# A change to a kernel

A Trainium2 kernel in raw Bass. Each change is traced through the code before it is run; then its result is given, and at the end why.

## The inputs

The reference program's inputs, by name, type and shape:

~~~text
L0_attn_x: float32 [32, 256, 128]
L0_attn_qkv_w: float32 [128, 384]
L0_attn_qkv_b: float32 [384]
L0_attn_rq_w: float32 [128, 32]
L0_attn_rq_b: float32 [32]
L0_attn_rkv_w: float32 [128, 64]
L0_attn_rkv_b: float32 [64]
L0_attn_rout_w: float32 [32, 128]
L0_attn_rout_b: float32 [128]
L0_attn_out_w: float32 [128, 128]
L0_attn_out_b: float32 [128]
L0_attn_gl_w: float32 [8, 1]
L0_attn_gr_w: float32 [8, 1]
L0_ffn_weight: float32 [128, 128]
L0_ffn_ln_gamma: float32 [128]
L0_ffn_ln_beta: float32 [128]
L1_attn_W_qkv: float32 [128, 384]
L1_attn_b_qkv: float32 [384]
L1_attn_W_out: float32 [128, 128]
L1_attn_b_out: float32 [128]
L1_attn_w_sur: float32 [128]
L1_attn_b_sur: float32 []
L1_attn_threshold: float32 []
L1_ffn_w1_w: float32 [512, 128]
L1_ffn_w1_s: float32 [512]
L1_ffn_w2_w: float32 [512, 128]
L1_ffn_w2_s: float32 [512]
L1_ffn_h1_w: float32 [512, 512]
L1_ffn_h1_s: float32 [512]
L1_ffn_h2_w: float32 [512, 512]
L1_ffn_h2_s: float32 [512]
L1_ffn_w3_w: float32 [128, 512]
L1_ffn_w3_s: float32 [128]
~~~

## The kernel

This version passes the check below. Parts that the changes do not touch are left out, as marked.

~~~python
from contextlib import ExitStack
import numpy as np
import concourse.bass as bass
from concourse import mybir
F32 = mybir.dt.float32
BF16 = mybir.dt.bfloat16
I32 = mybir.dt.int32
ALU = mybir.AluOpType
ACT = mybir.ActivationFunctionType
AX_X = mybir.AxisListType.X
P = 128
NB, T, D = 32, 256, 128
BLK = T // P
H, HD = 16, 8
HP = H // 2
NLAT, LH, LD = 64, 4, 32
POOL = T // NLAT
HID = 512
HC = HID // P
BANK = 512
# ... lines 21 to 23 left out
BIG = 1e30
SCALE = float(1.0 / np.sqrt(HD))
LN_EPS, FFN_LN_EPS, FFN_EPS, QB = 1e-5, 1e-3, 1e-5, 128.0
MIN_COSH = float(np.float32(1.0 + 1e-7))
PRE = 8
PRE_CHUNKS = NB * T // (P * PRE)
SCOLS = H * T + H * P
UNIT = 2 * BANK
UNITS = SCOLS // UNIT
def shape_constants():
    bf = np.dtype("bfloat16")
    q, k = np.arange(P)[:, None], np.arange(P)[None, :]
    c = {}
    c["ident"] = np.eye(P, dtype=np.float32)
    c["ident_bf"] = np.eye(P, dtype=bf)
    own = (k < q)
    first = own | ((q == 0) & (k == 0))
    prev = (k >= q) & (k >= 1)
    neg = lambda ok: np.where(ok, 0.0, -BIG)
# ... lines 43 to 49 stand in the diff
        chunk = (b * P + q) // POOL
        blocks.append(np.tile(neg((lat < chunk) | ((chunk == 0) & (lat == 0))), (1, LH)))
    c["winl"] = np.concatenate(blocks, 1).astype(bf)
    ok = (np.arange(P)[:, None] % NLAT) < np.arange(T)[None, :] // POOL
    c["winl_t"] = neg(ok).astype(bf)
    sel = np.zeros((P, H + LH // 2, P), np.float32)
    for h in range(H):
        sel[h, h, :] = 1
        sel[MLO + h, h, :] = 1
    for p in range(LH // 2):
        for e in range(2):
            sel[H + 2 * p + e, H + p, e * NLAT:(e + 1) * NLAT] = 1
            sel[MLO + H + 2 * p + e, H + p, e * NLAT:(e + 1) * NLAT] = 1
    c["sel"] = sel.astype(bf)
    rows = np.arange(P)[:, None, None] // NLAT
    heads = 2 * np.arange(LH // 2)[None, :, None] + rows
    c["lat_cols"] = (heads == (np.arange(LD) // (LD // LH))[None, None, :]).astype(np.float32)
    ones = np.zeros((P, LH // 2, 2 * LD), np.float32)
    ones[:, :, LD:LD + LH] = heads == np.arange(LH)[None, None, :]
    c["lat_ones"] = ones
    c["lat_rows"] = (np.arange(LD)[:, None] // (LD // LH) == np.arange(LH)[None, :]).astype(np.float32)
# ... lines 71 to 77 left out
    def __init__(self, sem, per=1, step=1, start=0):
        self.sem, self.per, self.step, self.start = sem, per, step, start
    def at(self, s, n=None):
        n = self.per if n is None else n
        each = self.per * self.step
        return s.t * each + (n * self.step + self.start - s.lag * each)
# ... lines 84 to 97 left out
        self.first, self.middle, self.last, self.end, self.out = (Sequence(t, LAG[n]) if n in phase.stages else None for n in LAG)
# ... lines 99 to 102 left out
class Buffer:
    def __init__(self, ap, uses, full, free):
        self.ap, self.uses, self.full, self.free = ap, uses, full, free
    def use(self, run, name):
        before = 0
# ... lines 108 to 113 left out
def nth(n, units):
    return sum((k in units) == (n in units) for k in range(n + 1))
class Use:
    def __init__(self, buffer, count):
        self.ap, self.full, self.free, self.count = buffer.ap, buffer.full, buffer.free, count
    def wait_free(self, pe):
        pe.wait_ge(self.free, self.count + 1)
    def wait_full(self, eng):
        eng.wait_ge(self.full, self.count + 1)
# ... lines 123 to 127 left out
def build(nc, A, out):
    ctx = ExitStack()
    with ctx:
        def sb(name, shape, dt=F32):
            return ctx.enter_context(nc.sbuf_tensor(name, list(shape), dt))
        def sem(name):
            return ctx.enter_context(nc.semaphore(name))
        ahead = []
        def sig(name, per=1, step=1, start=0):
            s = Signal(sem(name), per, step, start)
            if start:
                ahead.append(s)
# ... lines 140 to 146 stand in the diff
        w_qkv0, b_qk0, b_v0 = sb("w_qkv0", [P, 3 * D]), sb("b_qk0", [P, 2]), sb("b_v0", [P, D])
        w_rq, b_rq = sb("w_rq", [P, LD]), sb("b_rq", [LD, 1])
        w_rkv, b_rk, b_rv = sb("w_rkv", [P, 2 * LD]), sb("b_rk", [LD, 1]), sb("b_rv", [P, LD])
        w_rout, b_rout = sb("w_rout", [LD, D]), sb("b_rout", [P, D])
        w_out0, b_out0 = sb("w_out0", [P, D]), sb("b_out0", [P, D])
        gate_l, gate_r = sb("gate_l", [P, HD]), sb("gate_r", [P, HD])
        w_qs = sb("w_qs", [P, D])
        gam_col, bet_col = sb("gam_col", [P, 1]), sb("bet_col", [P, 1])
        w_qkv1, b_qk1, b_v1 = sb("w_qkv1", [P, 3 * D]), sb("b_qk1", [P, 2 * D]), sb("b_v1", [P, D])
# ... lines 156 to 158 left out
        h1t, h2t = sb("h1t", [P, HC, HID]), sb("h2t", [P, HC, HID])
# ... lines 160 to 170 left out
        def borrow(chunk_shape):
            nonlocal borrowed
            size = PRE_CHUNKS * int(np.prod(chunk_shape))
# ... lines 174 to 229 left out
        gated = zc[:, (UNITS - 1) * UNIT:UNITS * UNIT].rearrange("p (c t) -> p c t", c=HC)
        prob1 = zs
        y1 = local
        hid1, hid2, hid3 = (sb(n, [P, HC, T]) for n in ("hid1", "hid2", "hid3"))
        xatt, xold = sb("xatt", [P, BLK, D]), sb("xold", [P, BLK, D])
        scr = nc.dram_tensor("scr", [2, 2, P, len(SLOTS), T], BF16, kind="Internal").ap()
        pu = ctx.enter_context(nc.psum_tensor("pu", [P, 2, UNIT], F32))
        pav = ctx.enter_context(nc.psum_tensor("pav", [P, 2 * BANK], F32))
        pm = ctx.enter_context(nc.psum_tensor("pm", [P, 2, BANK], F32))
        F, M, L, E, O = "first", "middle", "last", "end", "out"
        MAX, MIN, EXP, COSH, SUB = ([f"{n}{u}" for u in range(UNITS)] for n in ("max", "min", "exp", "cosh", "sub"))
        uses = lambda stage, names: [(stage, n) for n in names]
        PAIRS = [use for u in range(UNITS) for use in ((M, EXP[u]), (L, COSH[u]))]
        UNIT_USES = [uses(M, MAX[0::2]) + uses(L, MIN[0::2]) + PAIRS[0::3] + uses(L, SUB[0::3]),
# ... lines 244 to 250 stand in the diff
        def buffer(name, ap, users):
            one = Buffer(ap, users, sem(name + "_full"), sig(name + "_free", start=1).sem)
            return {n: one for _, n in users}
        score_banks = buffer("unit0", pu[:, 0, :], UNIT_USES[0]) | buffer("unit1", pu[:, 1, :], UNIT_USES[1]) | buffer("av", pav[:, :], AV_USES)
        misc_banks = buffer("misc0", pm[:, 0, :], MISC_USES[0]) | buffer("misc1", pm[:, 1, :], MISC_USES[1])
        unit = avuse = lambda run, n: score_banks[n].use(run, n)
        misc = lambda run, n: misc_banks[n].use(run, n)
        loads = []
        consts_in, passed = sem("consts_in"), sem("passed")
# ... lines 260 to 277 left out
        masked0 = sig("masked0", UNITS + 1)
# ... lines 279 to 286 left out
        sqrt_done, ln_done, exp1_done, masked1 = (sig(n, UNITS) for n in ("sqrt_done", "ln_done", "exp1_done", "masked1"))
        SQUARED_BY_POOL, SUMMED_BY_POOL, SQUARED_LOG_BY_POOL = (1, 4), (4, 5), (2, 3, 5)
        sum_done = [sig("sum_done_dve", UNITS - len(SUMMED_BY_POOL)), sig("sum_done_pool", len(SUMMED_BY_POOL))]
        squared = [sig("squared_act", UNITS - len(SQUARED_BY_POOL)), sig("squared_pool", len(SQUARED_BY_POOL))]
        hid2_ready, hid3_ready, xold_ready = sig("hid2_ready"), sig("hid3_ready"), sig("xold_ready")
        sq_done = [sig("sq_done_act", UNITS - len(SQUARED_LOG_BY_POOL)), sig("sq_done_pool", len(SQUARED_LOG_BY_POOL))]
        sil_ready, hid1_ready = sig("sil_ready"), sig("hid1_ready")
        out_done = sig("out_done", 1, 16, start=1)
        dve_link = {F: sig("dve_first", DVE_LINKS[F]), M: sig("dve_middle", DVE_LINKS[M]), L: sig("dve_last", DVE_LINKS[L]), E: sig("dve_end", DVE_LINKS[E])}
        act_link = {M: sig("act_middle", 2), L: sig("act_last", 1)}
        pool_link = {F: sig("pool_first", 5)}
# ... lines 298 to 308 left out
        def links_of(eng, counters, run):
            seqs = {F: run.first, M: run.middle, L: run.last, E: run.end, O: run.out}
# ... lines 311 to 315 left out
                if phase.trips == 1:
                    iteration(Run(phase, phase.t0))
                else:
                    with eng.Fori(phase.t0, phase.t0 + phase.trips) as t:
                        iteration(Run(phase, t))
        block = ctx.enter_context(nc.Block())
        def row(ap, n=P):
            return ap.rearrange("(o n) -> o n", o=1).to_broadcast([n, ap.shape[0]])
# ... lines 324 to 330 stand in the diff
            (w_qkv0[:], A["L0_attn_qkv_w"]), (b_qk0[:], A["b_qk0_cols"]),
            (b_v0[:], row(A["L0_attn_qkv_b"][2 * D:3 * D])), (w_rq[:], A["L0_attn_rq_w"]), (b_rq[:], col(A["L0_attn_rq_b"])),
            (w_rkv[:], A["L0_attn_rkv_w"]), (b_rk[:], col(A["L0_attn_rkv_b"][0:LD])), (b_rv[:], row(A["L0_attn_rkv_b"][LD:2 * LD])),
            (w_rout[:], A["L0_attn_rout_w"]), (b_rout[:], row(A["L0_attn_rout_b"])), (w_out0[:], A["L0_attn_out_w"]),
            (b_out0[:], row(A["L0_attn_out_b"])), (gate_l[:], row(A["L0_attn_gl_w"].rearrange("a o -> (a o)"))),
            (gate_r[:], row(A["L0_attn_gr_w"].rearrange("a o -> (a o)"))), (w_tern, A["L0_ffn_weight"]),
            (gam_row, row(A["L0_ffn_ln_gamma"])), (bet_row, row(A["L0_ffn_ln_beta"])),
            (gam_col[:], col(A["L0_ffn_ln_gamma"])), (bet_col[:], col(A["L0_ffn_ln_beta"])),
# ... lines 339 to 341 left out
            (w1t[:], A["w1t"]), (w2t[:], A["w2t"]), (h1t[:], A["h1t"].rearrange("(c p) n -> p c n", p=P)),
# ... lines 343 to 351 left out
        def _(sp):
# ... lines 353 to 362 left out
            def stack(layer, s, run):
                sp.wait_ge(stacked[layer].sem, stacked[layer].at(s, 0))
                apart(sp)
                sp.wait_ge(parts_ready[layer].sem, parts_ready[layer].at(s))
                apart(sp)
                for side, cols in enumerate((slice(0, T), slice(T, 2 * T))):
                    for part in range(3):
                        slots = [n for n, pair in enumerate(SLOTS) if pair[side] == part]
                        step = slots[1] - slots[0]
                        sp.dma_start(scr[layer, side, :, slots[0]:slots[-1] + 1:step, :],
                                     bc(parts[:, part:part + 1, cols], [P, len(slots), T])).then_inc(scr_written[layer].sem, 16)
                sp.wait_ge(scr_written[layer].sem, scr_written[layer].at(s))
                apart(sp)
                if layer == 0 and run.middle is not None:
                    unit(run, f"exp{UNITS - 1}").wait_full(sp)
                    apart(sp)
                if layer == 1 and run.last is not None:
                    unit(run, f"cosh{UNITS - 1}").wait_full(sp)
                    apart(sp)
                half = P // 2
                for e in range(2):
                    sp.dma_start(q_st[layer][e * half:(e + 1) * half, :, e, :],
                                 scr[layer, 0].rearrange("(p e d) s t -> e (d s) p t", e=2, d=HD)[e]).then_inc(stacked[layer].sem, 16)
                sp.dma_start(k_st[layer][:], scr[layer, 1].rearrange("(p r) s t -> (r s) p t", p=HP)).then_inc(stacked[layer].sem, 16)
            def load_x(i):
                sp.dma_start(x[:], x_seq[bass.ds(i, 1)].rearrange("o p k d -> p (o k) d")).then_inc(x_in.sem, 16)
            def iteration(run):
# ... lines 390 to 392 left out
                if o:
                    misc(run, "yffn").wait_drained(sp)
# ... lines 395 to 409 left out
        def _(dve):
# ... lines 411 to 466 left out
            lim = float(np.float32(QB - FFN_EPS)) / QB
# ... lines 468 to 480 left out
            def moments(dst_st, dst_mv, dst_ve, src, eps, ready, link):
                for k in range(BLK):
                    last = V.bn_stats(dst_st[:, k, :], src[:, k, :])
# ... lines 484 to 488 left out
            def normed(dst, src, mvs, rstd, ready, s):
                dve.wait_ge(ready.sem, ready.at(s))
                for k in range(BLK):
                    last = V.tensor_scalar(dst[:, k, :], src[:, k, :], mvs[:, k, 0:1], rstd[:, k:k + 1], ALU.subtract, ALU.mult)
                return last
            def split1(m, link):
                dve.wait_ge(hi_ready[1].sem, hi_ready[1].at(m))
                link(V.tensor_tensor(resid[:], qk_t[:], parts[:, 0, :], ALU.subtract))
                link(V.tensor_copy(parts[:, 1, :], resid[:]))
                V.tensor_tensor(parts[:, 2, :], resid[:], parts[:, 1, :], ALU.subtract).then_inc(parts_ready[1].sem, 1)
            def head_norm(layer, use, dst, link, extra=None):
# ... lines 500 to 519 left out
            def latent_projections(run, f):
                u = misc(run, "rqkv")
# ... lines 522 to 527 left out
                V.tensor_tensor(rk_m[:], bc(rk_t[:].unsqueeze(1), [LD, LH, NLAT]), bc(lat_rows[:].unsqueeze(2), [LD, LH, NLAT]), ALU.mult).then_inc(rk_ready.sem, 1)
                V.tensor_tensor(rv_st[:, :, 0:LD], bc(rv[:].unsqueeze(1), [P, LH // 2, LD]), lat_cols[:], ALU.mult).then_inc(rv_ready.sem, 1)
# ... lines 530 to 554 left out
            def remote_bias(run):
                u = misc(run, "rem")
# ... lines 557 to 570 left out
            def layer0_out(run, m):
                u = misc(run, "y0")
# ... lines 573 to 577 left out
            def importance(l, link):
                dve.wait_ge(xs1_ready.sem, xs1_ready.at(l))
                link(V.tensor_reduce(out=imp[:], in_=xs1, axis=AX_X, op=ALU.add))
                V.tensor_scalar(imp[:], imp[:], b_sur[:], None, ALU.add).then_inc(imp_ready.sem, 1)
# ... lines 582 to 595 left out
            def sinh_series(m, link):
# ... lines 597 to 599 left out
                coefficients = [1.0 / np.prod(np.arange(2, 2 * k + 2, dtype=np.float64)) for k in (5, 4, 3, 2, 1)]
# ... lines 601 to 604 left out
            def embedding(m, link):
                dve.wait_ge(exps_ready.sem, exps_ready.at(m))
                V.tensor_tensor(ctime[:], epos[:], eneg[:], ALU.add)
                link(V.tensor_tensor(sfac[:], epos[:], eneg[:], ALU.subtract))
                link(V.scalar_tensor_tensor(sfac[:], sfac[:], 0.5, rnom[:], ALU.mult, ALU.mult), apart)
                link(V.copy_predicated(sfac[:], small[:].bitcast(I32), poly[:]))
                link(V.tensor_tensor(sfac[:], sfac[:], ksign[:], ALU.mult))
                e3 = emb[:].rearrange("p k (h d) -> p (k h) d", d=HD)
                link(V.tensor_tensor(e3, u_qk[:].rearrange("p k (h d) -> p (k h) d", d=HD), bc(sfac[:].unsqueeze(2), [P, NV, HD]), ALU.mult))
                V.tensor_scalar(e3[:, :, 0:1], ctime[:].unsqueeze(2), 0.5, None, ALU.mult).then_inc(emb_ready.sem, 1)
# ... lines 615 to 619 left out
            def clamp_minima(run):
                unit(run, f"min{UNITS - 1}").wait_drained(dve)
                V.tensor_scalar(zmin[:], zmin[:], MIN_COSH, None, ALU.max).then_inc(zmin_ready.sem, 1)
            def clamp_cosh(run, n):
                u = unit(run, f"cosh{n}")
                u.wait_full(dve)
                if n == UNITS - 1:
# ... lines 627 to 631 left out
            def sum_cosh(l, n):
                c = slice(n * UNIT, (n + 1) * UNIT)
                dve.wait_ge(sqrt_done.sem, sqrt_done.at(l, n + 1))
                V.tensor_tensor(zc[:, c], zc[:, c], zs[:, c], ALU.add).then_inc(sum_done[0].sem, 1)
            def least_squares(l, link):
                dve.wait_ge(zln_ready.sem, zln_ready.at(l))
                z3 = zd[:].rearrange("p (k h) -> p k h", k=BLK)
                link(V.scalar_tensor_tensor(nmax[1][:], z3, -1.0, z3, ALU.mult, ALU.mult))
                link(V.tensor_copy(nmax2[1][:, :, 0:H], nmax[1][:]))
                V.tensor_tensor(nmax2[1][:, :, MLO:MLO + H], nmax[1][:], nmax2[1][:, :, 0:H], ALU.subtract).then_inc(nmax_ready[1].sem, 1)
            def shift(run, l, n):
# ... lines 643 to 645 left out
                u = unit(run, f"sub{n}")
# ... lines 647 to 661 left out
            def output(run, o):
                u = misc(run, "yffn")
                dve.wait_ge(xold_ready.sem, xold_ready.at(o))
                u.wait_full(dve)
                V.tensor_tensor(xold[:], u.ap[:, 0:T].rearrange("p (k d) -> p k d", k=BLK), xold[:], ALU.add).then_inc(u.free, 1)
            def iteration(run):
# ... lines 668 to 671 left out
                for n in range(UNITS):
                    if m:
                        heads_reduced(unit(run, f"max{n}"), n, nblocks, ALU.max, True)
                    if f and n == 1:
                        dve.wait_ge(x_in.sem, x_in.at(f))
                        moments(st, mv, ve, x, LN_EPS, var0, link[F])
                if m:
                    latent_maxima(run, m, link[M])
                for n in range(UNITS):
                    if l:
                        heads_reduced(unit(run, f"min{n}"), n, zblocks, ALU.min, False)
                    if e and n == 1:
                        head_norm(1, avuse(run, "avT1"), y1, link[E], spike)
# ... lines 685 to 688 left out
                if f:
                    pool_tokens(run, f, link[F])
                for n in range(UNITS):
                    if l:
                        clamp_cosh(run, n)
                    if m and n == 2:
                        latent_out(run)
                    if m and n == 4:
                        latent_norm(run, link[M])
                if m:
                    remote_bias(run)
                if f:
# ... lines 701 to 722 stand in the diff
                    moments(st1, mv1, ve1, x1, LN_EPS, var1, link[M])
                if l:
                    shift(run, l, 0)
                if m:
                    normed(xn1, x1, mv1, rs1, rstd1, m).then_inc(xn1_ready.sem, 1)
                if l:
                    shift(run, l, 1)
                if e:
                    hidden3(run, 1)
                if m:
# ... lines 733 to 748 stand in the diff
        @block.gpsimd
        def _(pool):
            G = nc.gpsimd
            RMAX, RADD = bass.bass_isa.ReduceOp.max, bass.bass_isa.ReduceOp.add
            pool.wait_ge(zeros_set, 2)
            pool.sem_inc(pre_scale, 2)
            STEPS = 6
            with pool.Fori(0, PRE_CHUNKS // 2) as c:
                for k in range(2):
# ... lines 758 to 782 left out
            def power(dst, src, var, done, s):
                pool.wait_ge(var.sem, var.at(s))
                G.tensor_tensor(dst[:], src[:], mhalf[:, 0:BLK], ALU.pow).then_inc(done.sem, 1)
# ... lines 786 to 804 left out
            def hidden1(l):
                pool.wait_ge(sil_ready.sem, sil_ready.at(l))
                G.tensor_tensor(hid1[:], hid1[:], gated, ALU.mult).then_inc(hid1_ready.sem, 1)
# ... lines 808 to 813 left out
            def clip_input(run, f):
                if run.middle:
                    misc(run, "y0").wait_drained(pool)
# ... lines 817 to 822 left out
            def window(run, n):
                unit(run, f"exp{n}").wait_drained(pool)
# ... lines 825 to 836 left out
            def window_edge(m):
                pool.wait_ge(masked0.sem, masked0.at(m, UNITS))
# ... lines 839 to 842 left out
            def gate_remote(run):
                misc(run, "rem").wait_drained(pool)
                G.tensor_tensor(d4(gr), d4(remote), bc(gate_r[:].unsqueeze(1), [P, BLK * H, HD]), ALU.mult).then_inc(gr_ready.sem, 1)
            def sum_cosh(l, n):
                c = slice(n * UNIT, (n + 1) * UNIT)
                pool.wait_ge(sqrt_done.sem, sqrt_done.at(l, n + 1))
                G.tensor_tensor(zc[:, c], zc[:, c], zs[:, c], ALU.add).then_inc(sum_done[1].sem, 1)
# ... lines 850 to 853 left out
            def square_cosh(run, l, n):
                c = slice(n * UNIT, (n + 1) * UNIT)
                unit(run, f"cosh{n}").wait_drained(pool)
                G.tensor_tensor(zs[:, c], zc[:, c], zc[:, c], ALU.mult).then_inc(squared[1].sem, 1)
# ... lines 858 to 864 left out
            def iteration(run):
# ... lines 866 to 871 left out
                if f:
                    power(rs, ve, var0, rstd0, f)
                    normed(f)
                    power_again(f, link[F])
                    normed_again(f)
                if l:
                    if e:
                        avuse(run, "av1").wait_full(pool)
                    apart(pool)
                    G.tensor_copy(v_st[1][:, :, :, 0:HD], v_new[:].rearrange("p k (h d) -> p k h d", d=HD)).then_inc(v1_ready.sem, 1)
                if l:
                    hidden1(l)
                if f:
                    split0(f, link[F])
# ... lines 886 to 896 stand in the diff
                    G.tensor_tensor(x1res[:], x1[:], bc(b_out1[:].unsqueeze(1), [P, BLK, D]), ALU.add).then_inc(x1res_ready.sem, 1)
                if l:
                    for n in SUMMED_BY_POOL:
                        sum_cosh(l, n)
                if m:
                    power(rs1, ve1, var1, rstd1, m)
                if l:
                    square(l, 2)
# ... lines 905 to 924 left out
        def _(act):
            S = nc.scalar
            for dst, src in loads:
                act.dma_start(dst, src).then_inc(consts_in, 16)
# ... lines 929 to 949 left out
            def hi_part(layer, other, s):
                if other:
                    act.wait_ge(scr_written[1 - layer].sem, scr_written[1 - layer].at(other))
                S.activation(parts[:, 0, :], qk_t[:], ACT.Copy).then_inc(hi_ready[layer].sem, 1)
# ... lines 954 to 962 left out
            def copied(u, dst, src):
                u.wait_full(act)
                S.activation(dst, src, ACT.Copy).then_inc(u.free, 1)
# ... lines 966 to 969 left out
            def weights0(run, n):
                u = unit(run, f"exp{n}")
# ... lines 972 to 979 left out
            def norm_exps(m, link):
                act.wait_ge(mink_ready.sem, mink_ready.at(m))
                link(S.activation(lnw[:], mink[:], ACT.Ln))
                S.activation(rnom[:], lnw[:], ACT.Exp, scale=-0.5)
                link(S.activation(nom[:], lnw[:], ACT.Exp, scale=0.5))
                S.activation(epos[:], nom[:], ACT.Exp)
                S.activation(eneg[:], nom[:], ACT.Exp, scale=-1.0).then_inc(exps_ready.sem, 1)
            def operands1(run, m):
                u = misc(run, "embT")
                u.wait_full(act)
                if run.first:
                    act.wait_ge(parts_ready[0].sem, parts_ready[0].at(run.first))
                S.activation(qk_t[:], u.ap, ACT.Copy).then_inc(u.free, 1)
                u.wait_drained(act)
                hi_part(1, run.first, m)
            def silu(run, l, c):
# ... lines 996 to 998 left out
                S.activation(hid1[:, c, :], u.ap[:, 0:T], ACT.Silu, scale=s1[:, c:c + 1]).then_inc(u.free, 1)
# ... lines 1000 to 1009 left out
            def gelu(layer, done):
                flat = layer[:].rearrange("p c t -> p (c t)")
                S.activation(flat, flat, ACT.Gelu).then_inc(done.sem, 1)
            def square_cosh(run, n):
                c = slice(n * UNIT, (n + 1) * UNIT)
                unit(run, f"cosh{n}").wait_drained(act)
                S.activation(zs[:, c], zc[:, c], ACT.Square).then_inc(squared[0].sem, 1)
# ... lines 1017 to 1020 left out
            def root(l, n):
                c = slice(n * UNIT, (n + 1) * UNIT)
                done = squared[n in SQUARED_BY_POOL]
                act.wait_ge(done.sem, done.at(l, nth(n, SQUARED_BY_POOL)))
                S.activation(zs[:, c], zs[:, c], ACT.Sqrt, bias=minus1[:]).then_inc(sqrt_done.sem, 1)
# ... lines 1026 to 1037 left out
            def weights1(run, n):
                c = slice(n * UNIT, (n + 1) * UNIT)
                unit(run, f"sub{n}").wait_drained(act)
                S.activation(prob1[:, c], zc[:, c], ACT.Exp, scale=-SCALE).then_inc(exp1_done.sem, 1)
            def iteration(run):
                f, m, l, e, o = run.first, run.middle, run.last, run.end, run.out
                link = links_of(act, act_link, run)
                if o:
                    misc(run.before(), "f3_0").wait_drained(act)
                    misc(run.before(), "f3_1").wait_drained(act)
                    gelu(hid3, hid3_ready)
# ... lines 1049 to 1071 left out
                if m:
                    latent_weights(run)
                for n in range(UNITS + 1):
                    if m and n < UNITS:
                        weights0(run, n)
                    if m and n == UNITS:
                        u = misc(run, "latT")
                        copied(u, lat_t[:], u.ap[0:LD, 0:T])
                    if l and n and n - 1 not in SQUARED_BY_POOL:
# ... lines 1081 to 1093 stand in the diff
                    importance_exp(l)
                if m:
                    gate_exp(m)
                if e:
                    hidden(run, "f3", 0, hid3, g2)
                if l:
                    u = misc(run, "mT1")
                    copied(u, m_t[1][:], u.ap.bitcast(BF16)[:, 0:T])
                if m:
                    u = misc(run, "mixT")
# ... lines 1104 to 1106 left out
                        log(l, n)
                        square_log(l, n)
                    log(l, 2)
                if m:
                    u = misc(run, "x1T")
                    copied(u, xn1_t[:], u.ap[:, 0:T])
                if l:
                    log(l, 3)
                    weights1(run, 0)
# ... lines 1116 to 1131 stand in the diff
                for one in link.values():
                    one.end()
            phases(act, iteration)
        @block.tensor
        def _(pe):
            PE = nc.tensor
            pe.wait_ge(weights_ready, 1)
            def scores_by_query(u, layer, n, masks):
                u.wait_free(pe)
                per = 4 if n < 2 else 2
                width = BANK // per
                q = slice(0, P) if n < 2 else slice(P, T)
                for b in range(2):
                    bank = u.ap[:, b * BANK:(b + 1) * BANK]
                    for s in range(per):
# ... lines 1147 to 1154 stand in the diff
            def scores_by_key(u, layer, n, scores, shifts):
                u.wait_free(pe)
                for b in range(2):
                    if n < 4:
                        pairs, keys, queries, width = [2 * n + b], slice(0, P), slice(0, T), 2 * T
                    else:
                        pairs, keys, queries, width = [4 * (n - 4) + 2 * b, 4 * (n - 4) + 2 * b + 1], slice(P, T), slice(P, T), 2 * P
                    products = []
                    for s, hp in enumerate(pairs):
                        o, w = b * BANK + s * width, width // 2
                        if scores:
                            products.append((u.ap[:, o:o + width], k_st[layer][:, hp, keys], q_st[layer][:, hp, :, queries]))
                        if shifts:
                            products += [(u.ap[:, o + e * w:o + (e + 1) * w], sel[:, 2 * hp + e, :], m_t[layer][:, queries]) for e in range(2)]
                    for k, (dst, a, b_) in enumerate(products):
                        last = PE.matmul(dst, a, b_, start=(k == 0), stop=(k == len(products) - 1))
                last.then_inc(u.full, 1)
            def attend(use, layer, prob, groups=range(4)):
                if 0 in groups:
                    use.wait_free(pe)
                for v in groups:
                    for g in range(4):
                        h = 4 * v + g
                        PE.matmul(use.ap[32 * g:32 * g + 32, v * T:(v + 1) * T], v_st[layer][:, 0, h, :], prob[:, h * T:(h + 1) * T], start=True, stop=False)
                    for g in range(4):
                        h = 4 * v + g
                        last = PE.matmul(use.ap[32 * g:32 * g + 32, v * T + P:(v + 1) * T], v_st[layer][:, 1, h, :],
                                         prob[:, H * T + h * P:H * T + (h + 1) * P], start=False, stop=True)
                if 3 in groups:
                    last.then_inc(use.full, 1)
            def attended_t(use_t, layer):
                use_t.wait_free(pe)
                for k in range(BLK):
                    for v in range(4):
                        last = PE.transpose(use_t.ap[:, k * BANK + v * P:k * BANK + (v + 1) * P], o_t[:, v, k * P:(k + 1) * P], ident[:])
                last.then_inc(use_t.full, 1)
            def transposed(u, srcs):
                u.wait_free(pe)
                for n, src in enumerate(srcs):
                    last = PE.transpose(u.ap[:, n * P:(n + 1) * P], src, ident[:])
                last.then_inc(u.full, 1)
            def maxima_t(u, layer, s):
                pe.wait_ge(nmax_ready[layer].sem, nmax_ready[layer].at(s))
                u.wait_free(pe)
                for k in range(BLK):
                    last = PE.transpose(u.ap.bitcast(BF16)[:, k * P:(k + 1) * P], nmax2[layer][:, k, :], ident_bf[:])
                last.then_inc(u.full, 1)
            def project0(run):
# ... lines 1203 to 1205 left out
                PE.matmul(u.ap[:, 0:T], w_qkv0[:, 0:D], xn_t[:], start=True, stop=True)
                PE.matmul(u.ap[:, T:2 * T], w_qkv0[:, D:2 * D], xn_t[:], start=True, stop=True).then_inc(u.full, 1)
            def project_latent(run, f):
                u = misc(run, "rqkv")
                u.wait_free(pe)
                pe.wait_ge(pooled_ready.sem, pooled_ready.at(f))
                PE.matmul(u.ap[0:LD, 0:T], w_rq[:], xn_t[:], start=True, stop=True)
                PE.matmul(u.ap[0:LD, T:T + NLAT], w_rkv[:, 0:LD], pooled[:, 0, :], start=True, stop=True)
                PE.matmul(u.ap[:, T + NLAT:T + NLAT + LD], pooled[:].rearrange("p a l -> p (a l)"), w_rkv[:, LD:2 * LD], start=True, stop=True).then_inc(u.full, 1)
            def project_values0(run):
                u = misc(run, "v")
                u.wait_free(pe)
                for k in range(BLK):
                    last = PE.matmul(u.ap[:, k * P:(k + 1) * P], xn_t[:, k * P:(k + 1) * P], w_qkv0[:, 2 * D:3 * D], start=True, stop=True)
                last.then_inc(u.full, 1)
            def latent_scores(run, m):
# ... lines 1222 to 1224 left out
                for k in range(BLK):
                    PE.matmul(u.ap[:, k * T:(k + 1) * T], rq_t[:, k * P:(k + 1) * P], rk_m[:].rearrange("p h l -> p (h l)"), start=(k == 0), stop=False)
                PE.matmul(u.ap, ident_bf[:], winl[:], start=False, stop=True).then_inc(u.full, 1)
            def latent_scores_t(run):
# ... lines 1229 to 1231 left out
                for p in range(LH // 2):
                    PE.matmul(u.ap[:, p * T:(p + 1) * T], rk_m[:, 2 * p:2 * p + 2, :].rearrange("p h l -> p (h l)"), rq_t[:], start=(p == 0), stop=False)
                    PE.matmul(u.ap[:, p * T:(p + 1) * T], sel[:, H + p, :], m_t[0][:], start=False, stop=False)
                    last = PE.matmul(u.ap[:, p * T:(p + 1) * T], ident_bf[:], winl_t[:], start=False, stop=(p == LH // 2 - 1))
                last.then_inc(u.full, 1)
            def latent_attend(run, m):
# ... lines 1238 to 1241 left out
                for p in range(LH // 2):
                    last = PE.matmul(u.ap[0:2 * LD, 0:T], rv_st[:, p, :], prob_l[:, p, :], start=(p == 0), stop=(p == LH // 2 - 1))
                last.then_inc(u.full, 1)
            def latent_tokens(run):
# ... lines 1246 to 1249 left out
                for k in range(BLK):
                    last = PE.transpose(u.ap[:, k * 2 * LD:(k + 1) * 2 * LD], lo_t[:, k * P:(k + 1) * P], ident[0:2 * LD, 0:2 * LD])
                last.then_inc(u.full, 1)
            def latent_back(run):
# ... lines 1254 to 1256 left out
                for k in range(BLK):
                    last = PE.transpose(u.ap[0:LD, k * P:(k + 1) * P], lat[:, k, :], ident[:])
                last.then_inc(u.full, 1)
            def latent_project(run):
                misc(run, "latT").wait_drained(pe)
                u = misc(run, "rem")
                u.wait_free(pe)
                for k in range(BLK):
                    last = PE.matmul(u.ap[:, k * D:(k + 1) * D], lat_t[:, k * P:(k + 1) * P], w_rout[:], start=True, stop=True)
                last.then_inc(u.full, 1)
            def mixed_t(run, m):
                pe.wait_ge(mixed_ready.sem, mixed_ready.at(m))
                transposed(misc(run, "mixT"), [mixed[:, 0, :], mixed[:, 1, :]])
            def layer0_out(run, m):
                misc(run, "mixT").wait_drained(pe)
                u = misc(run, "y0")
                u.wait_free(pe)
                pe.wait_ge(xq_ready.sem, xq_ready.at(m))
                for k in range(BLK):
                    c = slice(k * P, (k + 1) * P)
                    PE.matmul(u.ap[:, c], out_t[:, c], w_out0[:], start=True, stop=False)
                    last = PE.matmul(u.ap[:, c], xq_t[:, c], w_qs[:], start=False, stop=True)
                last.then_inc(u.full, 1)
            def project1(run, m):
                pe.wait_ge(xn1_ready.sem, xn1_ready.at(m))
                transposed(misc(run, "x1T"), [xn1[:, 0, :], xn1[:, 1, :]])
                misc(run, "x1T").wait_drained(pe)
                for k, name in enumerate(("qkv1a", "qkv1b")):
                    u = misc(run, name)
                    u.wait_free(pe)
                    PE.matmul(u.ap[:, 0:3 * D], xn1_t[:, k * P:(k + 1) * P], w_qkv1[:], start=True, stop=True).then_inc(u.full, 1)
            def feed1(run, c):
                u = misc(run, f"f1_{c}")
                u.wait_free(pe)
# ... lines 1291 to 1304 stand in the diff
                for k in range(BLK):
                    c = slice(k * P, (k + 1) * P)
                    for n in range(HC):
                        last = PE.matmul(u.ap[:, c], hid3[:, n, c], w3t[:, n, :], start=(n == 0), stop=(n == HC - 1))
                last.then_inc(u.full, 1)
            def outputs_t(run):
                avuse(run, "avT1").wait_drained(pe)
                transposed(misc(run, "yT"), [y1[:, 0, :], y1[:, 1, :]])
            def output(run):
                misc(run, "yT").wait_drained(pe)
                u = misc(run, "y1")
                u.wait_free(pe)
                for k in range(BLK):
                    c = slice(k * P, (k + 1) * P)
                    last = PE.matmul(u.ap[:, c], out_t[:, c], w_out1[:], start=True, stop=True)
                last.then_inc(u.full, 1)
# ... lines 1321 to 1327 stand in the diff
                maxima(0, 1)
                if l:
                    feed1(run, 0)
                    feed1(run, 1)
                maxima(2)
                if e:
                    pe.wait_ge(v1_ready.sem, v1_ready.at(e))
                    pe.wait_ge(masked1.sem, masked1.at(e))
# ... lines 1336 to 1348 left out
                minima(0)
                if m:
                    maxima_t(misc(run, "mT"), 0, m)
                minima(1)
# ... lines 1353 to 1355 left out
                minima(2)
                if e:
                    outputs_t(run)
                minima(3)
                if f:
                    project0(run)
                minima(4)
                if e:
                    output(run)
                minima(5)
                if m:
                    latent_scores_t(run)
                for n in range(UNITS):
                    if m:
                        scores_by_key(unit(run, f"exp{n}"), 0, n, True, True)
                    if l:
                        scores_by_key(unit(run, f"cosh{n}"), 1, n, True, False)
                    if m and n == 1:
                        latent_attend(run, m)
                    if m and n == 3:
                        latent_tokens(run)
                    if m and n == 5:
                        latent_back(run)
                if m:
# ... lines 1380 to 1388 stand in the diff
                if f:
                    project_values0(run)
                if m:
                    attended_t(avuse(run, "avT0"), 0)
# ... lines 1393 to 1398 stand in the diff
                    mixed_t(run, m)
                if l:
                    misc(run, "mT1").wait_drained(pe)
                shifts(0)
                if m:
                    layer0_out(run, m)
                shifts(1)
                if e:
                    feed(run, "f3", 1, h2t, hid2)
                if m:
                    project1(run, m)
# ... lines 1410 to 1420 stand in the diff
       "L0_attn_rout_b", "L0_attn_out_w", "L0_attn_out_b", "L0_attn_gl_w", "L0_attn_gr_w", "L0_ffn_weight", "L0_ffn_ln_gamma",
       "L0_ffn_ln_beta", "L1_attn_W_qkv", "L1_attn_b_qkv", "L1_attn_W_out", "L1_attn_b_out", "L1_attn_w_sur", "L1_attn_b_sur",
       "L1_attn_threshold", "L1_ffn_w1_s", "L1_ffn_w2_s", "L1_ffn_h1_s", "L1_ffn_h2_s", "L1_ffn_w3_s"]
_COLUMNS = ("L1_ffn_w1_s", "L1_ffn_w2_s", "L1_ffn_h1_s", "L1_ffn_h2_s")
_TRANSPOSED = {"w1t": "L1_ffn_w1_w", "w2t": "L1_ffn_w2_w", "h1t": "L1_ffn_h1_w", "h2t": "L1_ffn_h2_w", "w3t": "L1_ffn_w3_w"}
def kernel(**inputs):
    import concourse.bacc as bacc
    from concourse.bass_utils import run_bass_kernel_spmd
    nc = bacc.Bacc("TRN2", target_bir_lowering=False, num_devices=1)
    arrays, A = {}, {}
    laid = {n: np.ascontiguousarray(inputs[n]).reshape(inputs[n].shape or (1,)) for n in _IN}
    laid |= {n: np.ascontiguousarray(np.asarray(inputs[src]).T) for n, src in _TRANSPOSED.items()}
    laid["b_qk0_cols"] = np.ascontiguousarray(np.asarray(inputs["L0_attn_qkv_b"])[:2 * D].reshape(2, P).T)
    laid |= {n + "_cols": np.ascontiguousarray(laid.pop(n).reshape(HC, P).T) for n in _IN if n in _COLUMNS}
# ... lines 1435 to 1442 left out
~~~

## The check

Each version is built for the chip and then run in the instruction-level simulator with its race detector on. The run must end, and the outputs must be finite and agree with the reference within bounds. A version can fail by a data race, a semaphore race, a deadlock, NaN or inf, wrong values, a read of memory that it has not written, or a refusal by the build. The simulator fills memory that was never written with NaN and refuses most reads of bytes that still belong to an earlier tile. The race detector takes semaphore waits and drains, with what follows from them, as order. Queue order serves between TensorE's matmuls and transposes, except in the row-tile case below; on another engine it does not order a compute instruction's write after an earlier compute instruction's read, whatever the distance. It also counts as data races, when nothing orders them, two engines on one PSUM bank and 32-partition quadrant, reads included; two matmuls from different row tiles of one tiling mode into one bank and quadrant; and two Pool instructions in which different Q7 cores both read or both write the same 16 partitions, the cores being counted from each operand's start partition. A wait on an engine's compute instruction covers its earlier compute instructions. Most reads of SBUF or PSUM bytes last written under another tensor's name are refused, padding included.

## Change 1, to the kernel above

~~~diff
--- before.py
+++ after.py
@@ -43,7 +43,6 @@
     c["win0"] = np.tile(neg(first), (1, 4)).astype(bf)
     c["win1"] = np.concatenate([neg(prev), neg(own)], 1).astype(bf)
     c["cau0"] = np.tile(-neg(k <= q), (1, 4)).astype(bf)
-    c["cau1"] = np.concatenate([np.zeros((P, P)), -neg(k <= q)], 1).astype(bf)
     lat = np.arange(NLAT)[None, :]
     blocks = []
     for b in range(BLK):
@@ -140,7 +139,7 @@
             return s
         ident, ident_bf = sb("ident", [P, P]), sb("ident_bf", [P, P], BF16)
         win0, win1 = sb("win0", [P, BANK], BF16), sb("win1", [P, T], BF16)
-        cau0, cau1 = sb("cau0", [P, BANK], BF16), sb("cau1", [P, T], BF16)
+        cau0 = sb("cau0", [P, BANK], BF16)
         winl, winl_t = sb("winl", [P, BANK], BF16), sb("winl_t", [P, T], BF16)
         sel = sb("sel", [P, H + LH // 2, P], BF16)
         lat_cols, lat_rows = sb("lat_cols", [P, LH // 2, LD]), sb("lat_rows", [LD, LH])
@@ -244,7 +243,7 @@
                      uses(M, MAX[1::2]) + uses(L, MIN[1::2]) + PAIRS[1::3] + uses(L, SUB[1::3])]
         MISC_ORDER = uses(L, ["f1_0", "f1_1", "f1_2", "f1_3"]) + [
                       (M, "lmax"), (M, "mT"), (F, "xT"), (E, "yT"), (F, "qk"), (E, "y1"), (M, "lexp"), (M, "lo"), (M, "loT"), (M, "latT"),
-                      (M, "rem"), (F, "rqkv"), (O, "yffn"), (F, "v"), (E, "f3_0"), (L, "mT1"), (M, "mixT"), (M, "y0"),
+                      (M, "rem"), (F, "rqkv"), (F, "v"), (E, "f3_0"), (O, "yffn"), (L, "mT1"), (M, "mixT"), (M, "y0"),
                       (E, "f3_1"), (M, "x1T"), (M, "qkv1a"), (M, "qkv1b"), (L, "f2_0"), (L, "f2_1"), (M, "embT")]
         MISC_USES = [MISC_ORDER[0::2], MISC_ORDER[1::2]]
         AV_USES = uses(E, ["av1", "avT1"]) + PAIRS[2::3] + uses(M, ["av0", "avT0"]) + uses(L, SUB[2::3])
@@ -324,7 +323,7 @@
         def col(ap):
             return ap.rearrange("(p o) -> p o", o=1)
         for name, dst in (("ident", ident), ("ident_bf", ident_bf), ("win0", win0), ("win1", win1), ("cau0", cau0),
-                          ("cau1", cau1), ("winl", winl), ("winl_t", winl_t), ("sel", sel), ("lat_cols", lat_cols), ("lat_rows", lat_rows),
+                          ("winl", winl), ("winl_t", winl_t), ("sel", sel), ("lat_cols", lat_cols), ("lat_rows", lat_rows),
                           ("lat_ones", rv_st)):
             loads.append((dst[:], A[name]))
         loads += [
@@ -701,22 +700,24 @@
                     latent_projections(run, f)
                 if l:
                     sum_minima(l)
-                if o:
-                    output(run, o)
-                if l:
-                    for n in range(4):
+                    for n in range(2):
                         sum_cosh(l, n)
-                    importance(l, link[L])
                 if m:
                     head_norm(0, avuse(run, "avT0"), local, link[M])
                     avuse(run, "avT0").wait_drained(dve)
                     gate_logits(m, link[M])
                 if f:
                     values0(run, f)
+                if l:
+                    sum_cosh(l, 2)
+                    sum_cosh(l, 3)
+                    importance(l, link[L])
+                    least_squares(l, link[L])
+                if o:
+                    output(run, o)
                 if m:
                     mix(m, link[M])
                 if l:
-                    least_squares(l, link[L])
                     spikes(l, link[L])
                 if m:
                     layer0_out(run, m)
@@ -733,16 +734,15 @@
                     projections1(run, m, link[M])
                 if m:
                     sinh_series(m, link[M])
+                    embedding(m, link[M])
                 if l:
                     shift(run, l, 2)
-                if m:
-                    embedding(m, link[M])
-                if l:
                     shift(run, l, 3)
+                if m:
+                    split1(m, link[M])
+                if l:
                     shift(run, l, 4)
                     shift(run, l, 5)
-                if m:
-                    split1(m, link[M])
                 for one in link.values():
                     one.end()
             phases(dve, iteration)
@@ -886,11 +886,13 @@
                 for n in range(UNITS):
                     if m:
                         window(run, n)
-                    if l and n in SQUARED_BY_POOL:
+                    if l and n == SQUARED_BY_POOL[0]:
                         square_cosh(run, l, n)
                 if m:
                     window_edge(m)
                     gate_remote(run)
+                if l:
+                    square_cosh(run, l, SQUARED_BY_POOL[1])
                 if l:
                     if e:
                         misc(run, "y1").wait_drained(pool)
@@ -1081,13 +1083,13 @@
                         square_cosh(run, n - 1)
                 if l:
                     minima_root(l, link[L])
-                    for n in range(4):
+                    for n in range(2):
                         root(l, n)
                 if m:
                     copied(avuse(run, "av0"), o_t[:].rearrange("p v t -> p (v t)"), pav[:, :])
                 if l:
-                    root(l, 4)
-                    root(l, 5)
+                    for n in range(2, UNITS):
+                        root(l, n)
                 S.preload_act_table_set(LOG_EXP)
                 if l:
                     minima_log(l)
@@ -1116,16 +1118,16 @@
                     weights1(run, 1)
                     log(l, 4)
                     square_log(l, 4)
+                if m:
+                    norm_exps(m, link[M])
+                if l:
                     log(l, 5)
-                if m:
-                    norm_exps(m, link[M])
-                if l:
                     hidden(run, "f2", 0, hid2, g1)
+                if m:
+                    operands1(run, m)
+                if l:
                     weights1(run, 2)
                     hidden(run, "f2", 1, hid2, g1)
-                if m:
-                    operands1(run, m)
-                if l:
                     weights1(run, 3)
                     weights1(run, 4)
                     weights1(run, 5)
@@ -1147,8 +1149,11 @@
                         h = (8 * n if n < 2 else 4 * (n - 2)) + per * b + s
                         PE.matmul(bank[:, s * width:(s + 1) * width], q_st[layer][:, h // 2, h % 2, q], k_st[layer][:, h // 2, 0:width],
                                   start=(s == 0), stop=False)
-                    mask = masks[0 if n < 2 else 1]
+                    mask = masks[0 if n < 2 or layer else 1]
                     wide = mask.shape[1]
+                    if n >= 2 and layer:
+                        last = PE.matmul(bank.rearrange("p (h k) -> p h k", k=T)[:, :, P:T], ident_bf[:], masks[0][:, 0:2 * P], start=False, stop=True)
+                        continue
                     for o in range(0, BANK, wide):
                         last = PE.matmul(bank[:, o:o + wide], ident_bf[:], mask[:], start=False, stop=(o + wide == BANK))
                 last.then_inc(u.full, 1)
@@ -1291,14 +1296,16 @@
                 w = slice(c * P, (c + 1) * P)
                 PE.matmul(u.ap[:, 0:T], w1t[:, w], xn1_t[:], start=True, stop=True)
                 PE.matmul(u.ap[:, T:2 * T], w2t[:, w], xn1_t[:], start=True, stop=True).then_inc(u.full, 1)
-            def feed(run, name, a, w, src):
+            def feed(run, name, a, w, src, chunks=(0, 1)):
                 u = misc(run, f"{name}_{a}")
-                u.wait_free(pe)
-                for c in range(2):
+                if 0 in chunks:
+                    u.wait_free(pe)
+                for c in chunks:
                     o = 2 * a + c
                     for k in range(HC):
                         last = PE.matmul(u.ap[:, c * T:(c + 1) * T], w[:, k, o * P:(o + 1) * P], src[:, k, :], start=(k == 0), stop=(k == HC - 1))
-                last.then_inc(u.full, 1)
+                if 1 in chunks:
+                    last.then_inc(u.full, 1)
             def feed_out(run):
                 u = misc(run, "yffn")
                 u.wait_free(pe)
@@ -1321,7 +1328,7 @@
             def iteration(run):
                 f, m, l, e, o = run.first, run.middle, run.last, run.end, run.out
                 maxima = lambda *units: [scores_by_query(unit(run, f"max{n}"), 0, n, (win0, win1)) for n in units if m]
-                minima = lambda *units: [scores_by_query(unit(run, f"min{n}"), 1, n, (cau0, cau1)) for n in units if l]
+                minima = lambda *units: [scores_by_query(unit(run, f"min{n}"), 1, n, (cau0,)) for n in units if l]
                 shifts = lambda *units: [scores_by_key(unit(run, f"sub{n}"), 1, n, False, True) for n in units if l]
                 if m:
                     pe.wait_ge(stacked[0].sem, stacked[0].at(m))
@@ -1380,9 +1387,6 @@
                     latent_project(run)
                 if f:
                     project_latent(run, f)
-                if o:
-                    pe.wait_ge(hid3_ready.sem, hid3_ready.at(o))
-                    feed_out(run)
                 if m:
                     pe.wait_ge(masked0.sem, masked0.at(m))
                     attend(avuse(run, "av0"), 0, prob0)
@@ -1393,6 +1397,9 @@
                 if e:
                     pe.wait_ge(hid2_ready.sem, hid2_ready.at(e))
                     feed(run, "f3", 0, h2t, hid2)
+                if o:
+                    pe.wait_ge(hid3_ready.sem, hid3_ready.at(o))
+                    feed_out(run)
                 if l:
                     maxima_t(misc(run, "mT1"), 1, l)
                 if m:
@@ -1410,11 +1417,13 @@
                 shifts(2, 3)
                 if l:
                     pe.wait_ge(hid1_ready.sem, hid1_ready.at(l))
-                    for a in range(2):
-                        feed(run, "f2", a, h1t, hid1)
+                    feed(run, "f2", 0, h1t, hid1)
+                    feed(run, "f2", 1, h1t, hid1, [0])
                 if m:
                     pe.wait_ge(emb_ready.sem, emb_ready.at(m))
                     transposed(misc(run, "embT"), [emb[:, 0, 0:D], emb[:, 1, 0:D], emb[:, 0, D:2 * D], emb[:, 1, D:2 * D]])
+                if l:
+                    feed(run, "f2", 1, h1t, hid1, [1])
                 shifts(4, 5)
             phases(pe, iteration)
 _IN = ["L0_attn_x", "L0_attn_qkv_w", "L0_attn_qkv_b", "L0_attn_rq_w", "L0_attn_rq_b", "L0_attn_rkv_w", "L0_attn_rkv_b", "L0_attn_rout_w",
~~~

### Trace

1. Hunks, in order.
 - `cau1` goes from the constants, the SBUF tensors and the loads.
 - `MISC_ORDER`: `yffn` moves behind `v` and `f3_0`, so bank parity changes.
 - DVE: `sum_cosh` splits 0-1 / 2-3; `importance`, `least_squares` and `output` move; `embedding` goes before `shift` 2, `split1` before `shift` 4.
 - Pool: `square_cosh` of unit 4 goes behind `gate_remote`.
 - ACT: roots 2-3 go behind the av0 copy; `norm_exps` and `operands1` move earlier.
 - PE: layer-1 mask as one strided matmul; `feed` gains `chunks`; `feed_out` moves behind `feed(run, "f3", 0, h2t, hid2)`; embT goes between the two f2_1 chunks.

2. Mask. For `n >= 2`, per = 2 and width = 256, so a bank holds two heads of 256 keys. The removed mask was zeros for keys 0..127 and `-neg(k <= q)` for 128..255. The new output `bank.rearrange("p (h k) -> p h k", k=T)[:, :, P:T]` addresses columns 128..255 and 384..511, 256 in all. `masks[0][:, 0:2 * P]` is two 128-wide copies of the same triangle. Adding nothing to the other columns equals adding zeros. `last` is set in this branch before `continue`. For layer 0, `mask` is still index 0 or 1 of `(win0, win1)`. No printed use of `cau1` survives. Values agree.

3. Misc banks. The entries from index 14 are now rem 14, rqkv 15, v 16, f3_0 17, yffn 18, mT1 19, mixT 20, y0 21, f3_1 22, x1T 23, qkv1a 24, qkv1b 25, f2_0 26, f2_1 27, embT 28. Bank 0 goes rem, v, yffn, mixT, f3_1, qkv1a, f2_0, embT. Bank 1 goes rqkv, f3_0, mT1, y0, x1T, qkv1b, f2_1. PE issues v, f3_0, feed_out, mT1, mixT, y0, f3_1, which matches each bank's order.

4. Does the middle deadlock? yffn needs v freed: DVE runs `values0` before `output`. f3_0 needs rqkv freed: `latent_projections` stands earlier on DVE. mT1 needs f3_0 freed: ACT runs `hidden(run, "f3", 0, hid3, g2)` before copying mT1. mixT needs yffn freed: DVE runs `output` before `mix`. `least_squares` waits `zln_ready`, whose ACT producer is partly in left-out lines; the printed `minima_log(l)` follows the roots and does not need DVE's later work. Roots 2-5 now follow the av0 copy; av0 needs `masked0`, and Pool reaches the masks without any root. DVE's `head_norm` on avT0 needs that copy, and DVE sums 2-3 only afterwards. No cycle appears.

5. Does the tail deadlock? PE issues f2_0, f2_1 chunk 0, embT, f2_1 chunk 1, sub4, sub5. embT needs f2_0 freed; ACT runs `hidden(run, "f2", 0, hid2, g1)` before `operands1`. It also needs `emb_ready`, from DVE `embedding`, which needs `exps_ready` from `norm_exps`, earlier on ACT. `split1` needs `hi_ready[1]` from `operands1`; that waits on embT, SP's scratch writes and Pool's split, none of which needs sub4 or sub5. sub5 needs sub2 freed by `shift(run, l, 2)`, which precedes `split1`. `weights1(run, 2)` needs the same shift. It closes.

6. f2_1 in two calls: `if 0 in chunks: u.wait_free(pe)` runs once and `if 1 in chunks` increments once. Chunk 1's `start` clears the has_written bits of the bank, but chunk 0's four-matmul group is already finished, in other columns; the PSUM page states that bits are cleared, not data. embT is in bank 0. Sound.

7. `feed_out` and hid3. There is a single `hid3 = sb(...)`. At an iteration with `o`, ACT waits on f3 of `run.before()` and runs `gelu(hid3, hid3_ready)` in place. PE then waits `hid3_ready.at(o)` and `feed_out` reads `hid3[:, n, c]` for n = 0..3, all chunks. In the same iteration, with `e` live, ACT runs `hidden(run, "f3", 0, hid3, g2)`, which refills hid3 for the next block from f3_0. What keeps that refill behind feed_out's reads?

8. Before the change PE issued feed_out, then later f3_0. The f3_0 `then_inc(u.full, 1)` rode on a later matmul; matmuls complete in program order, so ACT's wait on f3_0 full covered feed_out's reads. Now PE issues f3_0 first, its last matmul increments full, and only then come `pe.wait_ge(hid3_ready.sem, ...)` and `feed_out(run)`. ACT's wait on f3_0 full covers only matmuls before it.

9. Does another wait of ACT close this? Before the call, ACT has `importance_exp` and `gate_exp`. `imp_ready` comes from DVE `importance`, which precedes `output(run, o)`, so it carries no word of yffn. Gate logits come from DVE before `output` too. The av0 copy follows PE's av0 matmuls, earlier than feed_out. The mT1 copy, which follows feed_out on PE, stands after `hidden` on ACT. The body of `hidden` is left out and unchanged by the diff; no printed line gives it a wait on yffn.

10. By hand in a steady trip t: PE finishes f3_0, increments; ACT starts writing `hid3[:, 0:2]`. Meanwhile PE waits for yffn's bank (v freed by DVE) and then reads hid3 chunks 0..3 in 8 matmuls. The write and read of chunks 0 and 1 are unordered; if ACT goes first, block o's output also uses block e's un-gelu'd values. On the first trips without `o`, and the final ones without `e`, there is no conflict; any middle trip has both. Chunks 2 and 3 are safe: DVE `hidden3(run, 1)` needs f3_1, issued after feed_out.

11. Remaining places. nmax2[1] is rewritten earlier now, but DVE's waits on this trip's min units cover PE's previous mT1. `square_cosh` for unit 4 has its own drained wait, and `root(4)` waits `squared[1]`. The link chains keep the same calls per stage in the same order.

12. Weighing: no cycle, illegal operand or wrong mask was found. The fault expected is the unordered ACT write of hid3 chunks 0-1 against PE's feed_out reads, present on every trip with both `e` and `o`. A race detector should meet it before any output comparison. The residual doubt is the unseen body of `hidden`. The forecast is a data race.

Verdict before the run: it fails with a data race (chance of passing: 7 in 100).

### Result

The version failed with a data race.

~~~text
RaceCondition: Single-core race (core 0)
WRITE(hid3) without proper synchronization with prior op READ(hid3) which is PE instruction #1150, but this WRITE is only synchronized with PE instructions through #1149.
Prior Instruction I-6344 :  PE Matmult wait:S[misc0_free]>=50 out=[dt.float32@pm_set:[[1024, 128], [1, 128]]] in=[dt.float32@w3t_set:[[512, 128], [1, 128]], dt.float32@hid3_set:[[1024, 128], [1, 128]]] start_tensor_calc=True stop_tensor_calc=False tile_size=(128, 128) tile_position=(0, 0) 
Current Instruction I-4164 : ACT Activation wait:S[misc1_full]>=42 out=[dt.float32@hid3_set:[[1024, 128], [1, 256]]] in=[dt.float32@pm_set+512:[[1024, 128], [1, 256]], 0, dt.float32@g2_set:[[4, 128], [1, 1]], 0] func=ActivationFunctionType.Identity 
~~~

## Trying a fix

Steps 7 to 10 found it: READ(hid3) #1150 is feed_out's first matmul, and the ACT WRITE of 256 columns, waiting misc1_full>=42, is synchronized only through #1149, f3_0's last. PE must issue feed_out before f3_0; it can stay behind project_values0.

~~~diff
--- before.py
+++ after.py
@@ -1395,10 +1395,10 @@
                 if m:
                     attended_t(avuse(run, "avT0"), 0)
+                if o:
+                    pe.wait_ge(hid3_ready.sem, hid3_ready.at(o))
+                    feed_out(run)
                 if e:
                     pe.wait_ge(hid2_ready.sem, hid2_ready.at(e))
                     feed(run, "f3", 0, h2t, hid2)
-                if o:
-                    pe.wait_ge(hid3_ready.sem, hid3_ready.at(o))
-                    feed_out(run)
                 if l:
                     maxima_t(misc(run, "mT1"), 1, l)
~~~

The f3_0 increment now follows every feed_out matmul, so ACT's wait covers all reads of hid3. Bank 0 still goes v, yffn, mixT and bank 1 rqkv, f3_0, mT1, so MISC_ORDER and all counts hold. feed_out waits for v to be freed by values0, which needs only avT0 and earlier PE work, so no cycle arises. The remaining risk is a second race behind this one, in the other moved calls. Chance of passing: 88 in 100.

The patched version passed the check.

The run confirms that issuing `feed_out` before `f3_0` cures the race; the patched version was not run on a chip. It gives up `f3_0` going ahead of `yffn`'s waits. "must issue" is too strong: an ACT wait for `yffn` full before its refill would also order the pair. "needs only avT0 and earlier PE work" names the PE side alone: `values0` also stands behind DVE's `sum_cosh`, which waits on ACT's `sqrt_done`, and parts of that chain are left out, so it is the passing run that shows no cycle there.

## Why change 1 failed

The check's rule decides: a wait on an engine's compute instruction covers its earlier compute instructions, not later ones. In the passing kernel `feed_out` preceded `f3_0` on PE, so ACT's wait on `f3_0` full, then in bank 0, covered its reads.

A chip could be harmed too. The Trainium skill's architecture page says engines run in parallel and synchronize only through semaphores, and PE may stall on `yffn`'s bank while ACT overwrites chunk 0. No chip run shows this.

The trace in hindsight. Steps 7 to 10 decided it, and they hold.

Step 9 left the unseen body of `hidden` open; the message settles that doubt, since ACT's write was ordered behind nothing later on PE than `f3_0`. Step 10's remark that chunks 2 and 3 are safe rests on the left-out body of `hidden3`, and the message names only chunk 0. The no-deadlock walks of steps 4 and 5 lean partly on left-out lines. The patched version keeps the tail of step 5 and the split feed of step 6 and passes, which supports both. Of step 4 it keeps the bank assignment and the DVE order, and swaps `feed_out` and `f3_0` on PE.

To carry over. When a PE consumer is moved behind another PE group whose full semaphore releases a different engine to rewrite the consumer's single-buffered input, check whether that release still follows the consumer's last read, or whether another wait of the rewriting engine covers that read.
